# A change to a kernel

A Trainium2 kernel in raw Bass. Each change is traced through the code before it is run; then its result is given, and at the end why.

## The inputs

The reference program's inputs, by name, type and shape:

~~~text
x: float32 [16, 192, 128, 128]
L0_conv_w: float32 [1, 1, 3, 3]
L0_conv_b: float32 [1]
L1_conv_conv1_w: float32 [48, 192]
L1_conv_mag_s_w: float32 [16, 16, 3, 3]
L1_conv_mag_s_b: float32 [16]
L1_conv_mag_f_w: float32 [16, 16]
L1_conv_mag_f_b: float32 [16]
L1_conv_mag_w: float32 [16, 16]
L1_conv_mag_b: float32 [16]
L1_conv_pha_w: float32 [16, 16]
L1_conv_pha_b: float32 [16]
L1_conv_conv_0_w: float32 [16, 16]
L1_conv_conv_0_b: float32 [16]
L1_conv_conv_1_w: float32 [16, 16]
L1_conv_conv_1_b: float32 [16]
L1_conv_conv2_w: float32 [192, 48]
~~~

## The kernel

This version passes the check below. Parts that the changes do not touch are left out, as marked.

~~~python
import math
from contextlib import ExitStack
import numpy as np
import concourse.bass as bass
from concourse import mybir
N, C, H, W = 16, 192, 128, 128
G, CG = 32, 6
Q = 4
LOADS = 4
GQ, CQ = G // Q, C // Q
C1, C0 = C // 4, C // 12
HALF = C // 2
KW = W // 2 + 1
LO = (H - int(H * math.cos(math.pi / 4))) // 2
BOX = int(H * math.cos(math.pi / 4))
WB = 8
WO = WB - 2
NBOX = BOX // WO
T = 2 * (C1 + 1)
EPS = 1e-5
ROUND = 12582912.0
TWO_PI = 6.283185
# ... lines 23 to 25 left out
    def fftconv(a, kern):
        length = a.shape[-1] + kern.shape[0] - 1
        return np.fft.ifft(np.fft.fft(a, n=length, axis=-1) * np.fft.fft(kern, n=length), axis=-1)
# ... lines 29 to 47 left out
def triple(m):
    return np.concatenate([-m.imag, m.real, m.imag], 1)
def constant_tables():
# ... lines 51 to 82 left out
    lane12[[C1, 2 * C1 + 1]] = np.tile(np.eye(2), (1, CG))
# ... lines 84 to 115 left out
def build(nc, x, tables, once, at, l0_w, l0_b, w1, w1_t, ws, ws_b, wf_in, wf_b, ww_t, ww_b,
          wp_t, wp_b, w0_t, w0_b, wc_t, wc_b, w2_t, out):
    f32 = mybir.dt.float32
    ALU = mybir.AluOpType
    ACT = mybir.ActivationFunctionType
    AX = mybir.AxisListType
    ctx = ExitStack()
    with ctx:
        def sb(name, shape):
            return ctx.enter_context(nc.sbuf_tensor(name, shape, f32))
        def sem(name):
            return ctx.enter_context(nc.semaphore(name))
# ... lines 128 to 130 left out
        FT = len(range(0, KW, WB)) * 128
# ... lines 132 to 136 left out
        ps = ctx.enter_context(nc.psum_tensor("ps", [128, 8, 512], f32))
        def tab(name, rows=128):
            s, k, o = at[name]
            return once_sb[0:rows, s:s + k] if o else table[0:rows, s:s + k]
        def real_row(name):
            k = at[name][1] // 3
            return tab(name)[:, k:3 * k]
        def imag_row(name):
            k = at[name][1] // 3
            return tab(name)[:, 0:2 * k]
# ... lines 147 to 183 left out
        off = [0]
        def take(rows, cols):
            s = off[0]
            off[0] += cols
            return raw[0:rows, s:s + cols]
        r_ws = take(C0, C0 * 9)
        r_wf = take(C0, C0)
# ... lines 191 to 210 left out
        s_tmp = work_r[:, 2, 512:512 + C0 * WO]
        S = {k: sem(k) for k in (
            "weights_in", "setup_dve", "setup_pe", "ones_set",
            "x_parts", "x_mean", "x_dev", "x_var", "x_sd", "x_rstd", "centred", "conv", "y_out",
            "y_parts", "y_mean", "y_dev", "y_var", "y_sd", "mix_w", "mix_bias", "mix_ready",
            "y_turned", "turned_a", "turned_b", "mixed", "mix_out",
            "plane_1", "plane_1_out", "plane_2", "plane_2_out",
            "squares", "square_sum", "magnitude", "inverse", "tangent", "arctan", "sign", "fold", "flip", "phase",
            "turned", "turned_out", "box_turned", "box_turned_out", "mag_mixed", "mixed_out",
            "box_mixed", "box_mixed_out", "whole", "fraction", "sine", "z_im", "z_re",
            "back_1", "back_1_out", "back_2", "back_squares", "back_copied",
            "abs_sum", "abs_done", "t_turned", "t_turned_act", "t_turned_dve", "final", "final_out", "link")}
        loaded = [sem(f"loaded{q}") for q in range(Q)]
# ... lines 224 to 226 left out
        NW = 26
        def chunk(q):
            return slice(q * CQ, (q + 1) * CQ)
        def parts_of(q):
            step = CQ // LOADS
            return [slice(q * CQ + i * step, q * CQ + (i + 1) * step) for i in range(LOADS)]
        def group(g):
            return slice(g * CG, (g + 1) * CG)
        PAIRS = C0 // 2
        FIRST, COLS = (C0, 2 * C0), (W, KW)
        def buf(k, i):
            if k == 0:
                return work_r[:, i, :]
            s = i * FT if i < 2 else 2 * FT + (i - 2) * C0 * KW
            return work_f[:, s:s + C0 * KW]
        def planes_of(k, i):
            return buf(k, i)[:, 0:C0 * COLS[k]].rearrange("p (w c) -> p c w", c=C0)
        def re_im(k):
            both = work_r[:, 0:2, :] if k == 0 else work_f[:, 0:2 * FT].rearrange("p (r x) -> p r x", r=2)
            return both[:, :, 0:C0 * COLS[k]].rearrange("p r (w c) -> p r c w", c=C0)
        SLICES = [(0, 0, 32), (0, 32, 64), (0, 64, 96), (0, 96, 128), (1, 0, 32), (1, 32, KW)]
        NS = len(SLICES)
        def sl(j, i):
            k, a, b = SLICES[j]
            return buf(k, i)[:, C0 * a:C0 * b]
        UNITS = [(0, 32 * t, 4) for t in range(4)] + [(1, 0, 4), (1, 32, 4), (1, KW - WB, 1)]
        UNIT_SLICE = (0, 1, 2, 3, 4, 5, 5)
        NU = len(UNITS)
        def turned_at(j, m):
            k, a, blocks = UNITS[j]
            s = (a // WB if blocks == 4 else 8) * 128
            if k == 0:
                return work_r[:, m, s:s + blocks * 128]
            return work_f[:, m * FT + s:m * FT + s + blocks * 128]
        FINAL = [(0, CQ, 8), (CQ, CQ, 8), (2 * CQ, 2 * CQ, 4)]
        FINAL_UNITS = [(c, m, w, v) for c, m, w in FINAL for v in range(W // (2 * w))]
        NF = len(FINAL_UNITS)
        READY = (8, 16, 32, 32)
# ... lines 265 to 291 left out
        def _(pe):
# ... lines 293 to 311 left out
            def x_average(n, q):
                pe.wait_ge(S["x_parts"], n * Q + q + 1)
                mm(ps[:, 4, 0:GQ], tab("average"), xmv[:, q % 2, :, 0], start=True, stop=True)\
                    .then_inc(S["x_mean"], 1)
            def x_variance(n, q):
                pe.wait_ge(S["x_dev"], n * Q + q + 1)
                mm(ps[:, 5, 0:GQ], tab("average"), dev[:, 0:GQ], start=True, stop=True)\
                    .then_inc(S["x_var"], 1)
            def conv(n, g):
                pe.wait_ge(S["centred"], n * G + g + 1)
                if g >= 2:
                    pe.wait_ge(S["y_out"], n * G + g - 1)
                for j in range(2):
                    c = slice(g * CG + 3 * j, g * CG + 3 * j + 3)
                    o = ps[:, 2 * (g % 2) + j, 0:3 * W].rearrange("p (c w) -> p c w", c=3)
                    mm(o, band[:, 1, :], image[:, c, :], start=True, stop=False)
                    mm(o[:, :, 1:W], band[:, 0, :], image[:, c, 0:W - 1], start=False, stop=False)
                    last = mm(o[:, :, 0:W - 1], band[:, 2, :], image[:, c, 1:W], start=False, stop=True)
                last.then_inc(S["conv"], 1)
            with pe.Fori(0, N) as n:
# ... lines 332 to 349 left out
                def mix_block(b):
                    pe.wait_ge(S["turned_a"], n * 32 + b + 1)
                    pe.wait_ge(S["turned_b"], n * 32 + b + 1)
                    if b % 2 == 0 and b >= 4:
                        pe.wait_ge(S["mix_out"], n * 16 + b // 2 - 1)
                    for i in range(4):
                        o = ps[:, (b // 2) % 2, ((b % 2) * 4 + i) * C1:((b % 2) * 4 + i + 1) * C1]
                        for half in range(2):
                            last = mm(o, work_r[0:HALF, b % 4, (4 * half + i) * 128:(4 * half + i + 1) * 128],
                                      w1s[:, half, :], start=half == 0, stop=half == 1)
                    last.then_inc(S["mixed"], 1)
# ... lines 361 to 373 left out
                pe.wait_ge(S["mix_out"], n * 16 + 16)
                def plane_1(u):
                    k, p = divmod(u, PAIRS)
                    if u >= 2:
                        pe.wait_ge(S["plane_1_out"], n * 2 * PAIRS + u - 1)
                    for i in range(2):
                        last = mm(ps[:, u % 2, i * 256:(i + 1) * 256], mix[:, :, FIRST[k] + 2 * p + i],
                                  tab("dft_h") if k else real_row("frft"), start=True, stop=True)
                    last.then_inc(S["plane_1"], 1)
                def plane_2(u):
                    k, cols = u // PAIRS, COLS[u // PAIRS]
                    name = "dft_w" if k else "frft"
                    pe.wait_ge(S["plane_1_out"], n * 2 * PAIRS + u + 1)
                    if u >= 2:
                        pe.wait_ge(S["plane_2_out"], n * 2 * PAIRS + u - 1)
                    for i in range(2):
                        o = ps[:, 2 + u % 2, i * 2 * cols:(i + 1) * 2 * cols]
                        a = hop[:, u % 2, i * 256:(i + 1) * 256]
                        mm(o, a[:, 0:128], real_row(name), start=True, stop=False)
                        last = mm(o, a[:, 128:256], imag_row(name), start=False, stop=True)
                    last.then_inc(S["plane_2"], 1)
                for u in range(2 * PAIRS):
                    plane_1(u)
                    if u >= 1:
                        plane_2(u - 1)
                plane_2(2 * PAIRS - 1)
                pe.wait_ge(S["plane_2_out"], n * 2 * PAIRS + 2 * PAIRS)
                def turn_unit(j):
                    k, a, blocks = UNITS[j]
                    pe.wait_ge(S["phase"], n * NS + UNIT_SLICE[j] + 1)
                    if j >= 1:
                        pe.wait_ge(S["turned_out"], n * NU + j)
                    for m in range(2):
                        for i in range(blocks):
                            c = C0 * (a + WB * i)
                            last = turn(ps[:, 4 + m, i * 128:(i + 1) * 128], buf(k, 2 + m)[:, c:c + C0 * WB], ident)
                    last.then_inc(S["turned"], 1)
                def mix_unit(j):
                    k, a, blocks = UNITS[j]
                    pe.wait_ge(S["turned_out"], n * NU + j + 1)
                    if j >= 1:
                        pe.wait_ge(S["mixed_out"], n * NU + j)
                    for m, weights in enumerate((blk_c, blk_c) if k else (blk_f, blk_p)):
                        for i in range(blocks):
                            last = mm(ps[:, 6 + m, i * 128:(i + 1) * 128],
                                      turned_at(j, m)[:, i * 128:(i + 1) * 128], weights[:], start=True, stop=True)
                    last.then_inc(S["mag_mixed"], 1)
                def turn_box(t):
                    if t >= 2:
                        pe.wait_ge(S["box_turned_out"], n * 4 + t - 1)
                    for i, j in enumerate(range(4 * t, min(4 * t + 4, NBOX))):
                        c = C0 * (LO - 1 + WO * j)
                        last = turn(ps[:, t % 2, i * 128:(i + 1) * 128], work_r[:, 2, c:c + C0 * WB], ident)
                    last.then_inc(S["box_turned"], 1)
                def conv_box(t):
                    for i in range(5):
                        o = ps[:, 1 + t, i * C0 * WO:(i + 1) * C0 * WO]
                        for dy in range(3):
                            last = mm(o, boxed[:, 5 * t + i, dy:dy + 128], blk_s[:, dy, :],
                                      start=dy == 0, stop=dy == 2)
                    last.then_inc(S["box_mixed"], 1)
# ... lines 435 to 449 left out
                def back_1(u):
                    k, p = divmod(u, PAIRS)
                    cols, name = COLS[k], "idft_h" if k else "ifrft"
                    if u == 0:
                        pe.wait_ge(S["z_re"], n * NS + 4)
                        pe.wait_ge(S["z_im"], n * NS + 4)
                    if u == PAIRS:
                        pe.wait_ge(S["z_re"], n * NS + NS)
                        pe.wait_ge(S["z_im"], n * NS + NS)
                    if u >= 2:
                        pe.wait_ge(S["back_1_out"], n * 2 * PAIRS + u - 1)
# ... lines 461 to 498 left out
                for t in range(16):
                    if t >= 4:
                        pe.wait_ge(S["t_turned_act" if t % 2 == 0 else "t_turned_dve"], n * 8 + t // 2 - 1)
                    for i in range(4):
                        j = 4 * t + i
# ... lines 504 to 518 left out
        def _(act):
            act.wait_ge(S["setup_dve"], 3)
            with act.Fori(0, N) as n:
                def centre(g):
                    nc.scalar.activation(image[:, group(g), :], image[:, group(g), :], ACT.Identity,
                                         bias=nmean0[:, g:g + 1]).then_inc(S["centred"], 1)
                def x_sd(q):
                    act.wait_ge(S["x_var"], n * Q + q + 1)
                    nc.scalar.activation(tiny[:, 0:GQ], ps[:, 5, 0:GQ], ACT.Sqrt, bias=eps_t[:]).then_inc(S["x_sd"], 1)
                x_sd(0)
                for q in range(Q):
                    act.wait_ge(S["x_rstd"], n * Q + q + 1)
                    for g in range(GQ):
                        centre(q * GQ + g)
                    if q + 1 < Q:
                        x_sd(q + 1)
                act.wait_ge(S["y_var"], n + 1)
                nc.scalar.activation(tiny[:], ps[:, 5, 0:G], ACT.Sqrt, bias=eps_t[:]).then_inc(S["y_sd"], 1)
                for b in range(32):
                    act.wait_ge(S["y_turned"], n * 32 + b + 1)
                    if b >= 4:
                        act.wait_ge(S["mixed"], n * 32 + b - 3)
                    nc.scalar.copy(work_r[0:HALF, b % 4, 0:512], ps[0:HALF, 2 + 2 * (b % 3), :]).then_inc(S["turned_a"], 1)
                act.wait_ge(S["mixed"], n * 32 + 32)
                pa = n * 2 * PAIRS
                def plane_1_out(u):
                    act.wait_ge(S["plane_1"], pa + u + 1)
                    if u >= 2:
                        act.wait_ge(S["plane_2"], pa + u - 1)
                    nc.scalar.copy(hop[:, u % 2, :], ps[:, u % 2, :]).then_inc(S["plane_1_out"], 1)
                def plane_2_out(u):
                    p = u - PAIRS
                    act.wait_ge(S["plane_2"], pa + u + 1)
                    nc.scalar.copy(re_im(1)[:, :, 2 * p:2 * p + 2, :],
                                   ps[:, 2 + u % 2, 0:4 * KW].rearrange("p (c r w) -> p r c w", c=2, r=2))\
                        .then_inc(S["plane_2_out"], 1)
                def fourier_out(i):
                    if i < PAIRS:
                        plane_1_out(PAIRS + i)
                    if i >= 1:
                        plane_2_out(PAIRS + i - 1)
                def squares(j):
                    if j == 0:
                        act.wait_ge(S["plane_2_out"], pa + PAIRS)
                    if j == 4:
                        act.wait_ge(S["plane_2_out"], pa + 2 * PAIRS)
                    nc.scalar.activation(sl(j, 2), sl(j, 0), ACT.Square)
                    nc.scalar.activation(sl(j, 3), sl(j, 1), ACT.Square).then_inc(S["squares"], 1)
                def magnitude(j):
                    act.wait_ge(S["square_sum"], n * NS + j + 1)
                    nc.scalar.activation(sl(j, 2), sl(j, 2), ACT.Sqrt)
                    nc.scalar.activation(sl(j, 3), sl(j, 0), ACT.Abs).then_inc(S["magnitude"], 1)
                def arctan(j):
                    act.wait_ge(S["tangent"], n * NS + j + 1)
                    nc.scalar.activation(sl(j, 3), sl(j, 3), ACT.Arctan).then_inc(S["arctan"], 1)
                def turned_out(j):
                    blocks = UNITS[j][2]
                    act.wait_ge(S["turned"], n * NU + j + 1)
                    nc.scalar.copy(turned_at(j, 0), ps[:, 4, 0:blocks * 128])
                    nc.scalar.mul(turned_at(j, 1), ps[:, 5, 0:blocks * 128], 2 / math.pi).then_inc(S["turned_out"], 1)
                def sine(j):
                    act.wait_ge(S["fraction"], n * NS + j + 1)
                    nc.scalar.activation(sl(j, 1), sl(j, 0), ACT.Sin, scale=TWO_PI)
                    nc.scalar.activation(sl(j, 3), sl(j, 0), ACT.Abs).then_inc(S["sine"], 1)
                    act.wait_ge(S["sine"], (n * NS + j) * 2 + 1)
                    nc.scalar.activation(sl(j, 3), sl(j, 3), ACT.Sin, scale=-TWO_PI, bias=half_pi[:]).then_inc(S["sine"], 1)
                for u in range(PAIRS):
                    plane_1_out(u)
                squares(0)
                fourier_out(0)
                squares(1)
                fourier_out(1)
                magnitude(0)
                fourier_out(2)
                squares(2)
                fourier_out(3)
                magnitude(1)
                fourier_out(4)
                squares(3)
                fourier_out(5)
                magnitude(2)
                fourier_out(6)
                magnitude(3)
                fourier_out(7)
                fourier_out(8)
                arctan(0)
                arctan(1)
                turned_out(0)
                arctan(2)
                turned_out(1)
                arctan(3)
                squares(4)
                squares(5)
                turned_out(2)
                magnitude(4)
                magnitude(5)
                turned_out(3)
                sine(0)
                sine(1)
                sine(2)
                arctan(4)
                sine(3)
                def back_1_out(u):
                    cols = COLS[u // PAIRS]
                    act.wait_ge(S["back_1"], pa + u + 1)
                    if u >= 2:
                        act.wait_ge(S["back_2"], pa + u - 1)
                    nc.scalar.copy(hop[0:cols, u % 2, :], ps[0:cols, u % 2, :]).then_inc(S["back_1_out"], 1)
                def back_squares(u):
                    act.wait_ge(S["back_2"], pa + u + 1)
                    if u >= 2:
                        act.wait_ge(S["abs_sum"], n * PAIRS + u - 1)
                    nc.scalar.activation(hop[:, 2 + u % 2, :], ps[:, 2 + u % 2, :], ACT.Square).then_inc(S["back_squares"], 1)
                for u in range(2 * PAIRS):
                    if u == PAIRS:
                        back_squares(u - 1)
                        sine(5)
                    back_1_out(u)
                    if 1 <= u < PAIRS:
                        back_squares(u - 1)
                    if u == 2:
                        arctan(5)
                        turned_out(4)
                    if u == 4:
                        turned_out(5)
                        turned_out(6)
                    if u == 6:
                        sine(4)
                    if u == PAIRS + 2:
                        act.wait_ge(S["abs_sum"], n * PAIRS + PAIRS)
                        nc.scalar.activation(mix[:, :, C0:2 * C0], mix[:, :, C0:2 * C0], ACT.Sqrt).then_inc(S["abs_done"], 1)
                for t in range(0, 16, 2):
                    act.wait_ge(S["t_turned"], n * 16 + t + 1)
                    nc.scalar.copy(work_r[0:T, t // 4, 512 * (t % 4):512 * (t % 4) + 512], ps[0:T, t % 4, :])\
                        .then_inc(S["t_turned_act"], 1)
        @block.gpsimd
        def _(pool):
            pool.memset(mix[:, :, C1:C1 + 1], 1.0).then_inc(S["ones_set"], 1)
            with pool.Fori(0, N) as n:
                def square_sum(j):
                    pool.wait_ge(S["squares"], n * NS + j + 1)
                    nc.gpsimd.tensor_tensor(sl(j, 2), sl(j, 2), sl(j, 3), ALU.add).then_inc(S["square_sum"], 1)
                def tangent(j):
                    pool.wait_ge(S["inverse"], (n * NS + j) * 2 + 2)
                    nc.gpsimd.tensor_tensor(sl(j, 3), sl(j, 1), sl(j, 3), ALU.mult).then_inc(S["tangent"], 1)
                def fraction(j):
                    pool.wait_ge(S["whole"], n * NS + j + 1)
                    nc.gpsimd.tensor_tensor(sl(j, 0), sl(j, 3), sl(j, 0), ALU.subtract).then_inc(S["fraction"], 1)
                def z_im(j):
                    pool.wait_ge(S["sine"], (n * NS + j) * 2 + 2)
                    if j < 4:
                        pool.wait_ge(S["box_mixed_out"], n * 3 + 3)
                    nc.gpsimd.tensor_tensor(sl(j, 1), sl(j, 2), sl(j, 1), ALU.mult).then_inc(S["z_im"], 1)
                for j in range(4):
                    square_sum(j)
                for j in range(4):
                    tangent(j)
                square_sum(4)
                square_sum(5)
                for j in range(3):
                    fraction(j)
                tangent(4)
                fraction(3)
                for j in range(4):
                    z_im(j)
                tangent(5)
                def abs_sum(u):
                    pool.wait_ge(S["back_squares"], n * PAIRS + u + 1)
                    v = hop[:, 2 + u % 2, :].rearrange("p (c r w) -> p c r w", c=2, r=2)
                    nc.gpsimd.tensor_tensor(mix[:, :, C0 + 2 * u:C0 + 2 * u + 2].rearrange("p w c -> p c w"),
                                            v[:, :, 0, :], v[:, :, 1, :], ALU.add).then_inc(S["abs_sum"], 1)
                for u in range(PAIRS):
                    abs_sum(u)
                    if u >= 4:
                        (fraction, fraction, z_im, z_im)[u - 4](4 + u % 2)
        @block.vector
        def _(dve):
            v = nc.vector
            linked = [0, None, 0]
            def link(ins):
                linked[0] += 1
                ins.then_inc(S["link"], 1)
                value = linked[0]
                if linked[1] is not None:
                    value = linked[1] * LINKS + value
                dve.wait_ge(S["link"], value)
            v.memset(eps_t[:], EPS)
            v.memset(half_pi[:], math.pi / 2)
            v.memset(bias_0[:], 0.0)
            dve.wait_ge(S["weights_in"], 19 * 16)
# ... lines 709 to 711 left out
            for kx in range(3):
                link(v.tensor_scalar(band[:, kx, :], tab("band0"), wraw0[:, kx:kx + 1], None, ALU.mult))
                for ky in (1, 2):
                    link(v.scalar_tensor_tensor(band[:, kx, :], tab(f"band{ky}"), wraw0[:, 3 * ky + kx:3 * ky + kx + 1],
                                                band[:, kx, :], ALU.mult, ALU.add))
            dve.wait_ge(S["setup_pe"], 1)
            v.tensor_copy(w1t_sb[:, :, 0:C0], ps[0:HALF, 0, 0:2 * C0].rearrange("p (s o) -> p s o", s=2))
            v.tensor_copy(r_sp, ps[0:C0, 1, 0:9 * C0])
            v.tensor_copy(r_fp, ps[0:C0, 2, 0:C0])
            v.tensor_tensor(bias_s[:], ps[:, 3, 0:C0], r_bw, ALU.add)
            link(v.tensor_tensor(bias_f[:], ps[:, 4, 0:C0], r_bw, ALU.add))
            link(v.tensor_scalar(bias_in[:], bias_s[:], tab("rows")[:, 0:1], None, ALU.mult))
            v.scalar_tensor_tensor(bias_in[:], bias_f[:], tab("rows")[:, 1:2], bias_in[:], ALU.mult, ALU.add)
            v.tensor_copy(p_exp, ps[:, 6, 0:C0])
            v.tensor_copy(c_exp, ps[:, 7, 0:C0])
            v.tensor_copy(bias_c[:], r_bc)
            v.tensor_copy(bias_0[:, 0:C0], r_b0)
            v.tensor_scalar(bias_p[:], r_bp, 1 / (2 * math.pi), None, ALU.mult)
            v.tensor_scalar(bias_q[:], r_bc, 1 / (2 * math.pi), None, ALU.mult)
            link(v.tensor_tensor(blk_o[0:T], ps[0:T, 5, 0:C].rearrange("p (c w) -> p c w", w=1).broadcast_to([T, C, 2]),
# ... lines 732 to 736 left out
            def spread(dst, src, mask, w):
                return v.tensor_tensor(dst.rearrange("p (b o) -> p b o", b=w),
                                       src.rearrange("p (b o) -> p b o", b=1).broadcast_to([128, w, C0]),
                                       mask.rearrange("p (b o) -> p b o", o=1).broadcast_to([128, w, C0]), ALU.mult)
# ... lines 741 to 750 left out
            LINKS = 43
            SETUP_LINKS = linked[0]
            def newton(dst, sd, var, k):
                t = newt[:, 0:k]
                link(v.reciprocal(dst, sd))
                link(v.tensor_tensor(t, dst, dst, ALU.mult))
                link(v.scalar_tensor_tensor(t, var, EPS, t, ALU.add, ALU.mult))
                link(v.tensor_scalar(t, t, -0.5, 1.5, ALU.mult, ALU.add))
                return v.tensor_tensor(dst, dst, t, ALU.mult)
            with dve.Fori(0, N) as n:
                linked[1] = n
                def x_parts(q):
                    dve.wait_ge(loaded[q], n * 16 * LOADS + 16 * LOADS)
                    for g in range(GQ):
                        for j in range(2):
                            c = (q * GQ + g) * CG + 3 * j
                            last = v.bn_stats(parts[:, g, 6 * j:6 * j + 6], image[:, c:c + 3, :])
                    link(last)
                    v.memset(scratch[:], 0.0)
                    for g in range(GQ):
                        last = v.bn_aggr(xmv[:, q % 2, g, :], parts[:, g, :])
                    last.then_inc(S["x_parts"], 1)
                def x_dev(q):
                    gs = slice(q * GQ, (q + 1) * GQ)
                    dve.wait_ge(S["x_mean"], n * Q + q + 1)
                    v.tensor_copy(mean0[:, gs], ps[:, 4, 0:GQ])
                    v.tensor_scalar(nmean0[:, gs], ps[:, 4, 0:GQ], -1.0, None, ALU.mult)
                    link(v.tensor_tensor(dev[:, 0:GQ], xmv[:, q % 2, :, 0], ps[:, 4, 0:GQ], ALU.subtract))
                    link(v.tensor_tensor(dev[:, 0:GQ], dev[:, 0:GQ], dev[:, 0:GQ], ALU.mult))
                    v.tensor_tensor(dev[:, 0:GQ], dev[:, 0:GQ], xmv[:, q % 2, :, 1], ALU.add).then_inc(S["x_dev"], 1)
                def x_rstd(q):
                    gs = slice(q * GQ, (q + 1) * GQ)
                    dve.wait_ge(S["x_sd"], n * Q + q + 1)
                    newton(rstd0[:, gs], tiny[:, 0:GQ], ps[:, 5, 0:GQ], GQ).then_inc(S["x_rstd"], 1)
# ... lines 785 to 788 left out
                for q in range(Q):
                    if q + 1 < Q:
                        x_parts(q + 1)
                    for i in range(GQ):
# ... lines 793 to 795 left out
                        y = image[:, group(g), :].rearrange("p (a c) w -> p a (c w)", a=2)
                        v.scalar_tensor_tensor(y, o, rstd0[:, g:g + 1], y, ALU.mult, ALU.add).then_inc(S["y_out"], 1)
                        dve.wait_ge(S["y_out"], n * G + g + 1)
                        for j in range(2):
# ... lines 800 to 810 left out
                v.tensor_copy(mean1[:], ps[:, 4, 0:G])
                link(v.tensor_tensor(dev[:], ymv[:, :, 0], ps[:, 4, 0:G], ALU.subtract))
                link(v.tensor_tensor(dev[:], dev[:], dev[:], ALU.mult))
                v.tensor_tensor(dev[:], dev[:], ymv[:, :, 1], ALU.add).then_inc(S["y_dev"], 1)
                dve.wait_ge(S["y_sd"], n + 1)
                link(newton(rstd1[:], tiny[:], ps[:, 5, 0:G], G))
# ... lines 817 to 820 left out
                link(last)
                link(v.tensor_reduce(col1[:].rearrange("p a b -> p (a b)"), prod[:].rearrange("p a b g -> p (a b) g"), AX.X, ALU.add))
                for half in range(2):
                    v.tensor_scalar(w1s[:, half, :], w1t_sb[:, half, :], col1[:, 0, half:half + 1], None, ALU.mult)
# ... lines 825 to 827 left out
                dve.wait_ge(S["mix_bias"], n + 1)
                v.tensor_tensor(bias_1[:], bias_0[:], ps[:, 6, 0:C1], ALU.subtract)
                link(v.tensor_scalar(tiny[:], mean0[:], wraw0[:, 9:10], None, ALU.add))
                link(v.tensor_tensor(const_o[0:T].rearrange("p (g c) w -> p g (c w)", g=G),
                                     tiny[0:T].rearrange("p (g c) -> p g c", c=1).broadcast_to([T, G, 2 * CG]),
                                     tab("lane12", T).rearrange("p (g c) -> p g c", g=1).broadcast_to([T, G, 2 * CG]),
                                     ALU.mult))
                v.scalar_tensor_tensor(blk_o[0:T], blk_o[0:T], tab("keep", T), const_o[0:T], ALU.mult, ALU.add)\
                    .then_inc(S["mix_ready"], 1)
                dve.wait_ge(S["mix_ready"], n + 1)
                def mix_out(u):
                    dve.wait_ge(S["mixed"], n * 32 + 2 * u + 2)
                    v.tensor_tensor(mix[:, 8 * u:8 * u + 8, 0:C1],
                                    ps[:, u % 2, 0:8 * C1].rearrange("p (w o) -> p w o", w=8),
                                    bias_1[:].rearrange("p (w o) -> p w o", w=1).broadcast_to([128, 8, C1]), ALU.add)\
                        .then_inc(S["mix_out"], 1)
                for b in range(32):
                    dve.wait_ge(S["y_turned"], n * 32 + b + 1)
                    if b >= 4:
                        dve.wait_ge(S["mixed"], n * 32 + b - 3)
                    v.tensor_copy(work_r[0:HALF, b % 4, 512:1024], ps[0:HALF, 3 + 2 * (b % 3), :]).then_inc(S["turned_b"], 1)
                    if b >= 3 and b % 2:
                        mix_out((b - 3) // 2)
                mix_out(15)
                for u in range(PAIRS):
                    dve.wait_ge(S["plane_2"], n * 2 * PAIRS + u + 1)
                    v.tensor_copy(re_im(0)[:, :, 2 * u:2 * u + 2, :],
                                  ps[:, 2 + u % 2, :].rearrange("p (c r w) -> p r c w", c=2, r=2))\
                        .then_inc(S["plane_2_out"], 1)
                def inverse(j):
                    dve.wait_ge(S["magnitude"], n * NS + j + 1)
                    v.scalar_tensor_tensor(sl(j, 3), sl(j, 2), 1e-30, sl(j, 3), ALU.max, ALU.add).then_inc(S["inverse"], 1)
                    dve.wait_ge(S["inverse"], (n * NS + j) * 2 + 1)
                    v.reciprocal(sl(j, 3), sl(j, 3)).then_inc(S["inverse"], 1)
                def phase(j):
                    dve.wait_ge(S["arctan"], n * NS + j + 1)
                    v.tensor_scalar(sl(j, 1), sl(j, 1), 0.0, 0.5, ALU.is_ge, ALU.subtract)
                    v.tensor_scalar(sl(j, 0), sl(j, 0), 0.0, 0.5, ALU.is_ge, ALU.subtract).then_inc(S["sign"], 1)
                    dve.wait_ge(S["sign"], n * NS + j + 1)
                    v.scalar_tensor_tensor(sl(j, 3), sl(j, 1), -math.pi / 2, sl(j, 3), ALU.mult, ALU.add).then_inc(S["fold"], 1)
                    dve.wait_ge(S["fold"], n * NS + j + 1)
                    v.tensor_tensor(sl(j, 3), sl(j, 3), sl(j, 0), ALU.mult).then_inc(S["flip"], 1)
                    dve.wait_ge(S["flip"], n * NS + j + 1)
                    v.scalar_tensor_tensor(sl(j, 3), sl(j, 1), math.pi / 4, sl(j, 3), ALU.mult, ALU.add).then_inc(S["phase"], 1)
                def box_out(t):
                    m = min(4, NBOX - 4 * t)
                    dve.wait_ge(S["box_turned"], n * 4 + t + 1)
                    src = ps[:, t % 2, 0:m * 128].rearrange("p (j h) -> p j h", j=m)[:, :, LO:LO + BOX]
                    dst = boxed[:, 4 * t:4 * t + m, LO + 1:LO + BOX + 1]
                    a, b = (1 if t == 0 else 0), (m - 1 if t == 3 else m)
                    if t == 0:
                        v.tensor_scalar(dst[:, 0, :], src[:, 0, :], tab("edge")[:, 0:1], None, ALU.mult)
                    if t == 3:
                        v.tensor_scalar(dst[:, m - 1, :], src[:, m - 1, :], tab("edge")[:, 1:2], None, ALU.mult)
                    v.tensor_copy(dst[:, a:b, :], src[:, a:b, :]).then_inc(S["box_turned_out"], 1)
                def mixed_out(j):
                    k, a, blocks = UNITS[j]
                    first, end = (KW - 1, KW) if blocks == 1 else (a, a + WB * blocks)
                    dve.wait_ge(S["mag_mixed"], n * NU + j + 1)
                    for m, bias in enumerate((bias_c, bias_q) if k else (bias_f, bias_p)):
                        inner = (max(first, LO), min(end, LO + BOX)) if k == 0 and m == 0 else (end, end)
                        for lo, hi, inside in ((first, inner[0], False), (*inner, True), (max(inner[1], first), end, False)):
                            if lo >= hi or (not inside and (lo, hi) == (end, end)):
                                continue
                            o = buf(k, 2 + m)[:, C0 * lo:C0 * hi].rearrange("p (w o) -> p w o", o=C0)
                            i = ps[:, 6 + m, C0 * (lo - a):C0 * (hi - a)].rearrange("p (w o) -> p w o", o=C0)
                            z = (bias_in if inside else bias)[:].rearrange("p (w o) -> p w o", w=1).broadcast_to([128, hi - lo, C0])
                            if inside:
                                last = v.scalar_tensor_tensor(o, i, tab("rows")[:, 1:2], z, ALU.mult, ALU.add)
                            else:
                                last = v.tensor_tensor(o, i, z, ALU.add)
                    last.then_inc(S["mixed_out"], 1)
                def whole(j):
                    dve.wait_ge(S["mixed_out"], n * NU + (j + 1 if j < 5 else NU))
                    v.tensor_scalar(sl(j, 0), sl(j, 3), ROUND, ROUND, ALU.add, ALU.subtract).then_inc(S["whole"], 1)
                def conv_out(t):
                    dve.wait_ge(S["box_mixed"], n * 3 + t + 1)
                    c = C0 * (LO + 30 * t)
                    o = work_r[:, 2, c:c + 480]
                    v.scalar_tensor_tensor(o, ps[:, 1 + t, 0:480], tab("rows")[:, 0:1], o, ALU.mult, ALU.add)\
                        .then_inc(S["box_mixed_out"], 1)
                def z_re(j):
                    dve.wait_ge(S["sine"], (n * NS + j) * 2 + 2)
                    if j == 0:
                        dve.wait_ge(S["box_mixed_out"], n * 3 + 3)
                    v.tensor_tensor(sl(j, 0), sl(j, 2), sl(j, 3), ALU.mult).then_inc(S["z_re"], 1)
                inverse(0)
                inverse(1)
                phase(0)
                inverse(2)
                phase(1)
                box_out(0)
                inverse(3)
                mixed_out(0)
                phase(2)
                box_out(1)
                box_out(2)
                whole(0)
                mixed_out(1)
                phase(3)
                box_out(3)
                whole(1)
                mixed_out(2)
                whole(2)
                inverse(4)
                mixed_out(3)
                whole(3)
                for t in range(3):
                    conv_out(t)
                for j in range(4):
                    z_re(j)
                inverse(5)
                phase(4)
                phase(5)
                mixed_out(4)
                whole(4)
                mixed_out(5)
                mixed_out(6)
                whole(5)
                z_re(4)
# ... lines 948 to 957 left out
                for u, (c, m, w, i) in enumerate(FINAL_UNITS):
                    dve.wait_ge(S["final"], n * NF + u + 1)
                    y = image[:, c:c + m, 2 * w * i:2 * w * (i + 1)].rearrange("p c (b w) -> p b c w", b=2)
                    o = ps[:, 2 * (u % 4):2 * (u % 4) + 2, 0:w * m].rearrange("p b (c w) -> p b c w", w=w)
                    v.tensor_tensor(y, y, o, ALU.add).then_inc(S["final_out"], 1)
            assert linked[0] - SETUP_LINKS == LINKS, linked[0] - SETUP_LINKS
def kernel(x, L0_conv_w, L0_conv_b, L1_conv_conv1_w, L1_conv_mag_s_w, L1_conv_mag_s_b, L1_conv_mag_f_w,
# ... lines 965 to 982 left out
    aps = {k: nc.dram_tensor(k, a.shape, mybir.dt.float32, kind="ExternalInput").ap() for k, a in arrays.items()}
    out = nc.dram_tensor("out", arrays["x"].shape, mybir.dt.float32, kind="ExternalOutput").ap()
    build(nc, at=at, out=out, **aps)
    return run_bass_kernel_spmd(nc, [arrays], core_ids=[0]).results[0]["out"]
~~~

## The check

Each version is built for the chip and then run in the instruction-level simulator with its race detector on. The run must end, and the outputs must be finite and agree with the reference within bounds. A version can fail by a data race, a semaphore race, a deadlock, NaN or inf, wrong values, a read of memory that it has not written, or a refusal by the build. The simulator fills memory that was never written with NaN and refuses most reads of bytes that still belong to an earlier tile.

## Change 1, to the kernel above

~~~diff
--- before.py
+++ after.py
@@ -214,7 +214,7 @@
             "x_parts", "x_mean", "x_dev", "x_var", "x_sd", "x_rstd", "centred", "conv", "y_out",
             "y_parts", "y_mean", "y_dev", "y_var", "y_sd", "mix_w", "mix_bias", "mix_ready",
             "y_turned", "turned_a", "turned_b", "mixed", "mix_out",
-            "plane_1", "plane_1_out", "plane_2", "plane_2_out",
+            "plane_1", "plane_1_out", "plane_2", "plane_2_out_r", "plane_2_out_f",
             "squares", "square_sum", "magnitude", "inverse", "tangent", "arctan", "sign", "fold", "flip", "phase",
             "turned", "turned_out", "box_turned", "box_turned_out", "mag_mixed", "mixed_out",
             "box_mixed", "box_mixed_out", "whole", "fraction", "sine", "z_im", "z_re",
@@ -244,13 +244,17 @@
         def re_im(k):
             both = work_r[:, 0:2, :] if k == 0 else work_f[:, 0:2 * FT].rearrange("p (r x) -> p r x", r=2)
             return both[:, :, 0:C0 * COLS[k]].rearrange("p r (w c) -> p r c w", c=C0)
+        LOTS = [(0, 4 * i, 4 * i + 4) for i in range(4)] + [(1, 0, 8), (1, 8, 16)]
+        NL = len(LOTS)
+        def lot(j, i):
+            k, a, b = LOTS[j]
+            return buf(k, i)[:, 0:C0 * COLS[k]].rearrange("p (w c) -> p w c", c=C0)[:, :, a:b]
         SLICES = [(0, 0, 32), (0, 32, 64), (0, 64, 96), (0, 96, 128), (1, 0, 32), (1, 32, KW)]
         NS = len(SLICES)
         def sl(j, i):
             k, a, b = SLICES[j]
             return buf(k, i)[:, C0 * a:C0 * b]
         UNITS = [(0, 32 * t, 4) for t in range(4)] + [(1, 0, 4), (1, 32, 4), (1, KW - WB, 1)]
-        UNIT_SLICE = (0, 1, 2, 3, 4, 5, 5)
         NU = len(UNITS)
         def turned_at(j, m):
             k, a, blocks = UNITS[j]
@@ -384,10 +388,13 @@
                     k, cols = u // PAIRS, COLS[u // PAIRS]
                     name = "dft_w" if k else "frft"
                     pe.wait_ge(S["plane_1_out"], n * 2 * PAIRS + u + 1)
-                    if u >= 2:
-                        pe.wait_ge(S["plane_2_out"], n * 2 * PAIRS + u - 1)
+                    if u >= 4:
+                        if u - 4 < PAIRS:
+                            pe.wait_ge(S["plane_2_out_r"], n * PAIRS + u - 3)
+                        else:
+                            pe.wait_ge(S["plane_2_out_f"], n * PAIRS + u - 3 - PAIRS)
                     for i in range(2):
-                        o = ps[:, 2 + u % 2, i * 2 * cols:(i + 1) * 2 * cols]
+                        o = ps[:, 2 + u % 4, i * 2 * cols:(i + 1) * 2 * cols]
                         a = hop[:, u % 2, i * 256:(i + 1) * 256]
                         mm(o, a[:, 0:128], real_row(name), start=True, stop=False)
                         last = mm(o, a[:, 128:256], imag_row(name), start=False, stop=True)
@@ -397,10 +404,10 @@
                     if u >= 1:
                         plane_2(u - 1)
                 plane_2(2 * PAIRS - 1)
-                pe.wait_ge(S["plane_2_out"], n * 2 * PAIRS + 2 * PAIRS)
+                pe.wait_ge(S["plane_2_out_f"], n * PAIRS + PAIRS)
                 def turn_unit(j):
                     k, a, blocks = UNITS[j]
-                    pe.wait_ge(S["phase"], n * NS + UNIT_SLICE[j] + 1)
+                    pe.wait_ge(S["phase"], n * NL + (NL if k else 4))
                     if j >= 1:
                         pe.wait_ge(S["turned_out"], n * NU + j)
                     for m in range(2):
@@ -550,27 +557,20 @@
                     p = u - PAIRS
                     act.wait_ge(S["plane_2"], pa + u + 1)
                     nc.scalar.copy(re_im(1)[:, :, 2 * p:2 * p + 2, :],
-                                   ps[:, 2 + u % 2, 0:4 * KW].rearrange("p (c r w) -> p r c w", c=2, r=2))\
-                        .then_inc(S["plane_2_out"], 1)
-                def fourier_out(i):
-                    if i < PAIRS:
-                        plane_1_out(PAIRS + i)
-                    if i >= 1:
-                        plane_2_out(PAIRS + i - 1)
+                                   ps[:, 2 + u % 4, 0:4 * KW].rearrange("p (c r w) -> p r c w", c=2, r=2))\
+                        .then_inc(S["plane_2_out_f"], 1)
                 def squares(j):
-                    if j == 0:
-                        act.wait_ge(S["plane_2_out"], pa + PAIRS)
-                    if j == 4:
-                        act.wait_ge(S["plane_2_out"], pa + 2 * PAIRS)
-                    nc.scalar.activation(sl(j, 2), sl(j, 0), ACT.Square)
-                    nc.scalar.activation(sl(j, 3), sl(j, 1), ACT.Square).then_inc(S["squares"], 1)
+                    k, a, b = LOTS[j]
+                    act.wait_ge(S["plane_2_out_f" if k else "plane_2_out_r"], n * PAIRS + b // 2)
+                    nc.scalar.activation(lot(j, 2), lot(j, 0), ACT.Square)
+                    nc.scalar.activation(lot(j, 3), lot(j, 1), ACT.Square).then_inc(S["squares"], 1)
                 def magnitude(j):
-                    act.wait_ge(S["square_sum"], n * NS + j + 1)
-                    nc.scalar.activation(sl(j, 2), sl(j, 2), ACT.Sqrt)
-                    nc.scalar.activation(sl(j, 3), sl(j, 0), ACT.Abs).then_inc(S["magnitude"], 1)
+                    act.wait_ge(S["square_sum"], n * NL + j + 1)
+                    nc.scalar.activation(lot(j, 2), lot(j, 2), ACT.Sqrt)
+                    nc.scalar.activation(lot(j, 3), lot(j, 0), ACT.Abs).then_inc(S["magnitude"], 1)
                 def arctan(j):
-                    act.wait_ge(S["tangent"], n * NS + j + 1)
-                    nc.scalar.activation(sl(j, 3), sl(j, 3), ACT.Arctan).then_inc(S["arctan"], 1)
+                    act.wait_ge(S["tangent"], n * NL + j + 1)
+                    nc.scalar.activation(lot(j, 3), lot(j, 3), ACT.Arctan).then_inc(S["arctan"], 1)
                 def turned_out(j):
                     blocks = UNITS[j][2]
                     act.wait_ge(S["turned"], n * NU + j + 1)
@@ -582,42 +582,31 @@
                     nc.scalar.activation(sl(j, 3), sl(j, 0), ACT.Abs).then_inc(S["sine"], 1)
                     act.wait_ge(S["sine"], (n * NS + j) * 2 + 1)
                     nc.scalar.activation(sl(j, 3), sl(j, 3), ACT.Sin, scale=-TWO_PI, bias=half_pi[:]).then_inc(S["sine"], 1)
-                for u in range(PAIRS):
+                for u in range(2 * PAIRS):
                     plane_1_out(u)
-                squares(0)
-                fourier_out(0)
-                squares(1)
-                fourier_out(1)
-                magnitude(0)
-                fourier_out(2)
-                squares(2)
-                fourier_out(3)
-                magnitude(1)
-                fourier_out(4)
-                squares(3)
-                fourier_out(5)
-                magnitude(2)
-                fourier_out(6)
-                magnitude(3)
-                fourier_out(7)
-                fourier_out(8)
-                arctan(0)
-                arctan(1)
+                    if u > PAIRS:
+                        plane_2_out(u - 1)
+                    if u in (3, 5, 7, 9):
+                        squares((u - 3) // 2)
+                    if u in (4, 6, 8, 10):
+                        magnitude((u - 4) // 2)
+                    if u in (6, 8, 10, 12):
+                        arctan((u - 6) // 2)
+                    if u == 13:
+                        squares(4)
+                    if u == 14:
+                        magnitude(4)
+                plane_2_out(2 * PAIRS - 1)
+                squares(5)
+                magnitude(5)
                 turned_out(0)
-                arctan(2)
                 turned_out(1)
-                arctan(3)
-                squares(4)
-                squares(5)
+                arctan(4)
                 turned_out(2)
-                magnitude(4)
-                magnitude(5)
                 turned_out(3)
-                sine(0)
-                sine(1)
-                sine(2)
-                arctan(4)
-                sine(3)
+                arctan(5)
+                for j in range(4):
+                    sine(j)
                 def back_1_out(u):
                     cols = COLS[u // PAIRS]
                     act.wait_ge(S["back_1"], pa + u + 1)
@@ -637,7 +626,6 @@
                     if 1 <= u < PAIRS:
                         back_squares(u - 1)
                     if u == 2:
-                        arctan(5)
                         turned_out(4)
                     if u == 4:
                         turned_out(5)
@@ -656,11 +644,13 @@
             pool.memset(mix[:, :, C1:C1 + 1], 1.0).then_inc(S["ones_set"], 1)
             with pool.Fori(0, N) as n:
                 def square_sum(j):
-                    pool.wait_ge(S["squares"], n * NS + j + 1)
-                    nc.gpsimd.tensor_tensor(sl(j, 2), sl(j, 2), sl(j, 3), ALU.add).then_inc(S["square_sum"], 1)
+                    pool.wait_ge(S["squares"], n * NL + j + 1)
+                    nc.gpsimd.tensor_tensor(lot(j, 2), lot(j, 2), lot(j, 3), ALU.add).then_inc(S["square_sum"], 1)
                 def tangent(j):
-                    pool.wait_ge(S["inverse"], (n * NS + j) * 2 + 2)
-                    nc.gpsimd.tensor_tensor(sl(j, 3), sl(j, 1), sl(j, 3), ALU.mult).then_inc(S["tangent"], 1)
+                    pool.wait_ge(S["inverse"], (n * NL + j) * 2 + 2)
+                    nc.gpsimd.tensor_tensor(lot(j, 3), lot(j, 1), lot(j, 3), ALU.mult).then_inc(S["tangent"], 1)
+                    nc.gpsimd.tensor_scalar(lot(j, 1), lot(j, 1), 0.0, 0.5, ALU.is_ge, ALU.subtract)
+                    nc.gpsimd.tensor_scalar(lot(j, 0), lot(j, 0), 0.0, 0.5, ALU.is_ge, ALU.subtract).then_inc(S["sign"], 1)
                 def fraction(j):
                     pool.wait_ge(S["whole"], n * NS + j + 1)
                     nc.gpsimd.tensor_tensor(sl(j, 0), sl(j, 3), sl(j, 0), ALU.subtract).then_inc(S["fraction"], 1)
@@ -669,19 +659,24 @@
                     if j < 4:
                         pool.wait_ge(S["box_mixed_out"], n * 3 + 3)
                     nc.gpsimd.tensor_tensor(sl(j, 1), sl(j, 2), sl(j, 1), ALU.mult).then_inc(S["z_im"], 1)
-                for j in range(4):
-                    square_sum(j)
-                for j in range(4):
-                    tangent(j)
+                square_sum(0)
+                square_sum(1)
+                tangent(0)
+                square_sum(2)
+                tangent(1)
+                square_sum(3)
+                tangent(2)
+                tangent(3)
                 square_sum(4)
                 square_sum(5)
-                for j in range(3):
-                    fraction(j)
                 tangent(4)
+                fraction(0)
+                fraction(1)
+                fraction(2)
+                tangent(5)
                 fraction(3)
                 for j in range(4):
                     z_im(j)
-                tangent(5)
                 def abs_sum(u):
                     pool.wait_ge(S["back_squares"], n * PAIRS + u + 1)
                     v = hop[:, 2 + u % 2, :].rearrange("p (c r w) -> p c r w", c=2, r=2)
@@ -849,26 +844,24 @@
                     if b >= 3 and b % 2:
                         mix_out((b - 3) // 2)
                 mix_out(15)
-                for u in range(PAIRS):
+                def plane_2_out(u):
                     dve.wait_ge(S["plane_2"], n * 2 * PAIRS + u + 1)
                     v.tensor_copy(re_im(0)[:, :, 2 * u:2 * u + 2, :],
-                                  ps[:, 2 + u % 2, :].rearrange("p (c r w) -> p r c w", c=2, r=2))\
-                        .then_inc(S["plane_2_out"], 1)
+                                  ps[:, 2 + u % 4, :].rearrange("p (c r w) -> p r c w", c=2, r=2))\
+                        .then_inc(S["plane_2_out_r"], 1)
                 def inverse(j):
-                    dve.wait_ge(S["magnitude"], n * NS + j + 1)
-                    v.scalar_tensor_tensor(sl(j, 3), sl(j, 2), 1e-30, sl(j, 3), ALU.max, ALU.add).then_inc(S["inverse"], 1)
-                    dve.wait_ge(S["inverse"], (n * NS + j) * 2 + 1)
-                    v.reciprocal(sl(j, 3), sl(j, 3)).then_inc(S["inverse"], 1)
+                    dve.wait_ge(S["magnitude"], n * NL + j + 1)
+                    v.scalar_tensor_tensor(lot(j, 3), lot(j, 2), 1e-30, lot(j, 3), ALU.max, ALU.add).then_inc(S["inverse"], 1)
+                    dve.wait_ge(S["inverse"], (n * NL + j) * 2 + 1)
+                    v.reciprocal(lot(j, 3), lot(j, 3)).then_inc(S["inverse"], 1)
                 def phase(j):
-                    dve.wait_ge(S["arctan"], n * NS + j + 1)
-                    v.tensor_scalar(sl(j, 1), sl(j, 1), 0.0, 0.5, ALU.is_ge, ALU.subtract)
-                    v.tensor_scalar(sl(j, 0), sl(j, 0), 0.0, 0.5, ALU.is_ge, ALU.subtract).then_inc(S["sign"], 1)
-                    dve.wait_ge(S["sign"], n * NS + j + 1)
-                    v.scalar_tensor_tensor(sl(j, 3), sl(j, 1), -math.pi / 2, sl(j, 3), ALU.mult, ALU.add).then_inc(S["fold"], 1)
-                    dve.wait_ge(S["fold"], n * NS + j + 1)
-                    v.tensor_tensor(sl(j, 3), sl(j, 3), sl(j, 0), ALU.mult).then_inc(S["flip"], 1)
-                    dve.wait_ge(S["flip"], n * NS + j + 1)
-                    v.scalar_tensor_tensor(sl(j, 3), sl(j, 1), math.pi / 4, sl(j, 3), ALU.mult, ALU.add).then_inc(S["phase"], 1)
+                    dve.wait_ge(S["sign"], n * NL + j + 1)
+                    dve.wait_ge(S["arctan"], n * NL + j + 1)
+                    v.scalar_tensor_tensor(lot(j, 3), lot(j, 1), -math.pi / 2, lot(j, 3), ALU.mult, ALU.add).then_inc(S["fold"], 1)
+                    dve.wait_ge(S["fold"], n * NL + j + 1)
+                    v.tensor_tensor(lot(j, 3), lot(j, 3), lot(j, 0), ALU.mult).then_inc(S["flip"], 1)
+                    dve.wait_ge(S["flip"], n * NL + j + 1)
+                    v.scalar_tensor_tensor(lot(j, 3), lot(j, 1), math.pi / 4, lot(j, 3), ALU.mult, ALU.add).then_inc(S["phase"], 1)
                 def box_out(t):
                     m = min(4, NBOX - 4 * t)
                     dve.wait_ge(S["box_turned"], n * 4 + t + 1)
@@ -911,34 +904,39 @@
                     if j == 0:
                         dve.wait_ge(S["box_mixed_out"], n * 3 + 3)
                     v.tensor_tensor(sl(j, 0), sl(j, 2), sl(j, 3), ALU.mult).then_inc(S["z_re"], 1)
+                for u in range(5):
+                    plane_2_out(u)
                 inverse(0)
+                plane_2_out(5)
+                plane_2_out(6)
                 inverse(1)
+                plane_2_out(7)
                 phase(0)
                 inverse(2)
                 phase(1)
+                inverse(3)
+                phase(2)
+                phase(3)
+                inverse(4)
                 box_out(0)
-                inverse(3)
                 mixed_out(0)
-                phase(2)
                 box_out(1)
                 box_out(2)
                 whole(0)
                 mixed_out(1)
-                phase(3)
+                inverse(5)
                 box_out(3)
                 whole(1)
                 mixed_out(2)
                 whole(2)
-                inverse(4)
+                phase(4)
                 mixed_out(3)
                 whole(3)
+                phase(5)
                 for t in range(3):
                     conv_out(t)
                 for j in range(4):
                     z_re(j)
-                inverse(5)
-                phase(4)
-                phase(5)
                 mixed_out(4)
                 whole(4)
                 mixed_out(5)
~~~

### Trace

1. Hunks in order.
 - The semaphore `plane_2_out` becomes `plane_2_out_r` and `plane_2_out_f`.
 - `LOTS`, `NL` = 6 and `lot` are added: channel ranges over all columns. `UNIT_SLICE` goes.
 - PE `plane_2` takes banks 2 + u % 4 with waits for u >= 4. `turn_unit` waits for 4 or 6 phases.
 - ACT `squares`, `magnitude` and `arctan` work on lots, in a new interleaved order.
 - Pool `square_sum` and `tangent` work on lots, and the two sign instructions move to Pool.
 - DVE `plane_2_out` becomes a function, `inverse` and `phase` use lots, and the order is new.

2. Constants: C0 = 16, PAIRS = 8, KW = 65, LO = 19, BOX = 90, NBOX = 15. `LOTS` is four lots of 4 channels for plane 0 and two of 8 for plane 1, so every channel is covered once. `lot` has shape [128, 128, 4] or [128, 65, 8], with partitions from dim 0 and steps inside the row.

3. Do four banks collide with earlier users? `plane_2(2)` first writes bank 4 and `plane_2(3)` bank 5. ACT and DVE last read those banks in the `turned_a` and `turned_b` copies. PE holds `pe.wait_ge(S["mix_out"], n * 16 + 16)`; `mix_out(15)` follows `mixed` 32, which follows all those copies. Closed.

4. Is reuse of each bank guarded? u = 4 waits r >= 1, the copy of u = 0. u = 11 waits r >= 8, the copy of u = 7. u = 12 waits f >= 1, the copy of u = 8 on ACT, and u = 15 waits f >= 4. `u - 3 - PAIRS` gives exactly these. Each new semaphore has one incrementing engine, so a count names one copy. Before `turn_unit` takes banks 4 and 5, PE waits f >= 8, and r = 8 was already required at u = 11.

5. Can the front half deadlock? PE runs `plane_1(u)` then `plane_2(u-1)`.
 - ACT at u = 3 does `squares(0)`, which needs r >= 2; DVE reaches that from `plane_1_out(1)`.
 - At u = 4, ACT copies plane_1 first, so DVE can finish `plane_2_out(4)` and enter `inverse(0)`, then `magnitude(0)` runs once `square_sum(0)` is done.
 - At u = 6, `magnitude(1)` needs `square_sum(1)`, which Pool runs before `tangent(0)`. `arctan(0)` needs `tangent(0)`, hence `inverse(0)`, already free. DVE's `plane_2_out(6)` needs `plane_1_out(6)`, issued earlier in the same trip.
 - At u = 8, `magnitude(2)` follows `tangent(0)` and `square_sum(2)`; `arctan(1)` needs `inverse(1)`, which sits after `plane_2_out(6)`.
 - At u = 9, `squares(3)` needs r >= 8; DVE's `plane_2_out(7)` precedes `phase(0)`, and `plane_2(7)` needs only r >= 4.
 - At u = 10, `arctan(2)` needs `inverse(2)`, behind `phase(0)`, whose arctan ran at u = 6. At u = 12, `arctan(3)` needs `inverse(3)`, behind `phase(1)`, whose arctan ran at u = 8.
 - At u = 13, `squares(4)` needs f >= 4, and ACT has copied units 8 to 11 by u = 12. `magnitude(4)` needs `square_sum(4)`, after `tangent(3)`. `squares(5)` has f = 8.
 The chain is acyclic.

6. Can the middle deadlock? DVE needs `magnitude(4)` before `box_out(0)`; ACT issues it before any `turned_out`. `inverse(5)` needs `magnitude(5)`, also before `turned_out(0)`. ACT's `arctan(4)` precedes `turned_out(2)` and needs only `inverse(4)` and Pool's `square_sum(5)`. `phase(4)` then follows. Pool's `tangent(5)` waits behind `fraction(2)`, which needs `whole(2)`; DVE issues `whole(2)` before `phase(4)` and `phase(5)`, with `inverse(5)` earlier still. ACT's `arctan(5)` follows `turned_out(3)`, which needs no `phase(5)`. `phase(5)` is therefore met before `conv_out`. The PE ordering of `turn_box`, `turn_unit` and `conv_box` is partly left out; `turn_unit(4)` formerly needed `phase(4)` after `z_re(3)`, so its prerequisite now arrives no later in dependency order.

7. Channel lots meet column slices: does any column user start before all lots finish? `turned_out(0)` overwrites buffers 0 and 1, columns 0 to 31, every channel, because `turned_at` maps there. That follows `turned`, and `turn_unit(0)` waits phase >= n·6 + 4. The fourth phase's last instruction reads `lot(3, 1)`, and `flip` was waited for. Plane 1 waits all 6. `whole(0)` and `mixed_out(0)` sit after `phase(3)` on DVE and behind `mag_mixed`. Closed by `n * NL + (NL if k else 4)`.

8. The box: `turn_box` reads buffer 2, columns 18 to 109. `mixed_out(0)` writes columns 0 to 31 after `box_out(0)`, `mixed_out(1)` columns 32 to 63 after boxes 1 and 2, and `mixed_out(2)` columns 64 to 95 after box 3. Those pairs kept their order. Whether `turn_box` follows a `turn_unit` lies in omitted lines; if it follows one, all plane 0 magnitudes are final.

9. Early start: `squares(0)` writes buffers 2 and 3 while DVE writes other channels of buffers 0 and 1. Rows `work_r` 2 and 3 were last read by mixing matmuls, and ACT waited `mixed` 32. The reads of channels 0 to 3 are covered by r >= 2. Bytes of concurrent accesses interleave, yet no element is shared: `plane_2_out(2)` starts at channel 4. The same holds for ACT copies into channels 8 to 15 beside Pool work on lot 4.

10. Signs on Pool: is `lot(j, 1)` overwritten too early? `tangent` reads it and the next Pool instruction rewrites it in place. The Trainium skill's GPSIMD page says each core serves its own 16 partitions of every instruction and begins the next after its share; the operands stay in one partition, so the warning about another core's partitions does not apply. ACT's readers of `lot(j, 0)` finished before `magnitude`, which precedes `inverse` and so `tangent`. `lot(j, 3)` is untouched by the signs, so `arctan` may overlap.

11. Does `sign` cover both sign writes? It is on the second instruction; every core completes its first share before its second, so completion covers both. DVE waits `sign` and `arctan`, then `fold`, then `flip`, each at n·6 + j + 1. Pool emits signs in order 0 to 5, so no other increment satisfies a wait.

12. Operand legality: Pool's `tensor_scalar` uses SBUF fp32 only, with no PSUM. The Trainium skill does not list its comparison operations for this engine; ordinary elementwise work belongs there, so a small doubt remains. The values of the signs are the same formula, ±0.5.

13. Remaining counters: `inverse` counts 12 per trip and waits `(n * NL + j) * 2 + 2`; `sine`, `whole` and `z_re` stay on `NS` and are unaffected. No `link` calls changed, so `LINKS` = 43 holds.

14. The forecast is a pass. The riskiest new access is `turned_out` overwriting sign data by columns while phases run by channels, closed by the `turn_unit` phase wait. Residual doubts are Pool's back-to-back overwrite, interleaved strided operands and omitted PE ordering.

Verdict before the run: it passes the check (chance of passing: 83 in 100).

### Result

The version passed the check.

## Why change 1 passed

A near version failed with a semaphore race:

~~~text
SemaphoreRace: Activation (I-4343) waits for semaphore $129 plane_2_out >= 8, which can be met by DVE (I-6883) (incremented it to 8) and also by Activation (I-4335) (incremented it to 9): on hardware the wait may pass after either.
~~~

From that version to this one:

~~~diff
--- before.py
+++ after.py
@@ -215,5 +215,5 @@
             "y_parts", "y_mean", "y_dev", "y_var", "y_sd", "mix_w", "mix_bias", "mix_ready",
             "y_turned", "turned_a", "turned_b", "mixed", "mix_out",
-            "plane_1", "plane_1_out", "plane_2", "plane_2_out",
+            "plane_1", "plane_1_out", "plane_2", "plane_2_out_r", "plane_2_out_f",
             "squares", "square_sum", "magnitude", "inverse", "tangent", "arctan", "sign", "fold", "flip", "phase",
             "turned", "turned_out", "box_turned", "box_turned_out", "mag_mixed", "mixed_out",
@@ -390,5 +390,8 @@
                     pe.wait_ge(S["plane_1_out"], n * 2 * PAIRS + u + 1)
                     if u >= 4:
-                        pe.wait_ge(S["plane_2_out"], n * 2 * PAIRS + u - 3)
+                        if u - 4 < PAIRS:
+                            pe.wait_ge(S["plane_2_out_r"], n * PAIRS + u - 3)
+                        else:
+                            pe.wait_ge(S["plane_2_out_f"], n * PAIRS + u - 3 - PAIRS)
                     for i in range(2):
                         o = ps[:, 2 + u % 4, i * 2 * cols:(i + 1) * 2 * cols]
@@ -402,5 +405,5 @@
                         plane_2(u - 1)
                 plane_2(2 * PAIRS - 1)
-                pe.wait_ge(S["plane_2_out"], n * 2 * PAIRS + 2 * PAIRS)
+                pe.wait_ge(S["plane_2_out_f"], n * PAIRS + PAIRS)
                 def turn_unit(j):
                     k, a, blocks = UNITS[j]
@@ -556,8 +559,8 @@
                     nc.scalar.copy(re_im(1)[:, :, 2 * p:2 * p + 2, :],
                                    ps[:, 2 + u % 4, 0:4 * KW].rearrange("p (c r w) -> p r c w", c=2, r=2))\
-                        .then_inc(S["plane_2_out"], 1)
+                        .then_inc(S["plane_2_out_f"], 1)
                 def squares(j):
                     k, a, b = LOTS[j]
-                    act.wait_ge(S["plane_2_out"], pa + k * PAIRS + b // 2)
+                    act.wait_ge(S["plane_2_out_f" if k else "plane_2_out_r"], n * PAIRS + b // 2)
                     nc.scalar.activation(lot(j, 2), lot(j, 0), ACT.Square)
                     nc.scalar.activation(lot(j, 3), lot(j, 1), ACT.Square).then_inc(S["squares"], 1)
@@ -659,7 +662,12 @@
                 square_sum(0)
                 square_sum(1)
-                for j in range(4):
-                    tangent(j)
-                    square_sum(j + 2)
+                tangent(0)
+                square_sum(2)
+                tangent(1)
+                square_sum(3)
+                tangent(2)
+                tangent(3)
+                square_sum(4)
+                square_sum(5)
                 tangent(4)
                 fraction(0)
@@ -841,5 +849,5 @@
                     v.tensor_copy(re_im(0)[:, :, 2 * u:2 * u + 2, :],
                                   ps[:, 2 + u % 4, :].rearrange("p (c r w) -> p r c w", c=2, r=2))\
-                        .then_inc(S["plane_2_out"], 1)
+                        .then_inc(S["plane_2_out_r"], 1)
                 def inverse(j):
                     dve.wait_ge(S["magnitude"], n * NL + j + 1)
~~~

The easiest place to break was the count that tells ACT which plane-0 copies have landed. The passing line is `act.wait_ge(S["plane_2_out_f" if k else "plane_2_out_r"], n * PAIRS + b // 2)`. DVE alone increments `plane_2_out_r` and ACT alone `plane_2_out_f`, so `r >= 8` means all eight DVE copies.

The near version used one `plane_2_out`. Its ACT wait `>= 8` is likely `squares(3)` at u = 9, where `pa + 0 + 16 // 2` gives 8 on the first trip. In that same trip ACT has just issued `plane_2_out(8)`, likely the increment to 9. On `plane_2_out`, PE's `plane_2(8)` waited only for a count of 5, so nothing made DVE's eighth copy precede ACT's increment. Seven DVE copies and one ACT copy also make 8, and `squares(3)` would read channels 14 and 15 too early. The rule behind the message, where every increment adds 1 as here: an increment that a wait does not count must be ordered after that wait or after the increments that it counts; ACT's was ordered after neither.

The Pool order matters too (not run as a separate fault). The near order put `square_sum(4)` before `tangent(3)`. ACT issues `squares(4)` at u = 13, after `arctan(3)` at u = 12, which needs `tangent(3)`: a cycle. The new order puts `tangent(3)` first.

The trace in hindsight. The forecast was right. Step 4 decided it: "Each new semaphore has one incrementing engine, so a count names one copy." Step 5 also closed the Pool order with `square_sum(4)` "after `tangent(3)`".

Step 5 is false in "`plane_2(7)` needs only r >= 4": it also waits `plane_1_out` >= 8, which ACT meets at u = 7. Step 10 is false in "readers of `lot(j, 0)` finished before `magnitude`": the last reader is the `ACT.Abs` inside `magnitude`, which carries that increment.

Step 12 is false in "ordinary elementwise work belongs there": the Trainium skill's GPSIMD page calls that engine the wrong choice for ordinary elementwise arithmetic, because the Vector engine is about twice as fast; that is a matter of speed, not of legality.

Step 14 named another access as riskiest than the one the near version broke. Steps 6 and 8 rested partly on left-out PE lines. The result settles, for the build and simulator, the Pool comparison of step 12 and the strided lots; it does not settle the chip.

To carry over. When two engines increment one semaphore and a reorder lets the second engine's increments begin before the first's are all in, check whether a mixed count can meet a wait; separate semaphores make the count name one engine's work. Also walk each reordered in-order queue for a cycle.
